# A change to a kernel

A Trainium2 kernel in Tile for eight cores. Each change is traced through the code before it is run; then its result is given, and at the end why.

## The inputs

From the reference program:

~~~python
kernel_name = 'mk_cond_resid_d4_seqx_r2_5446cb'
~~~

The reference program's inputs, by name, type and shape, before any split over the cores:

~~~text
x: bfloat16 [32, 128, 2048]
cond_128: bfloat16 [32, 128]
fside_S_0: bfloat16 [128]
L0_cond_weight: bfloat16 [128, 32, 9]
L0_cond_c_weight: bfloat16 [128, 128]
L1_cond_W0: bfloat16 [128, 128]
L1_cond_b0: bfloat16 [128]
L1_cond_W1: bfloat16 [128, 128]
L1_cond_b1: bfloat16 [128]
L1_cond_W2: bfloat16 [128, 8]
L1_cond_b2: bfloat16 [8]
L1_cond_weight: bfloat16 [8, 128, 128, 1]
L1_cond_bias_k: bfloat16 [8, 128]
L2_cond_W0: bfloat16 [128, 128]
L2_cond_b0: bfloat16 [128]
L2_cond_W1: bfloat16 [128, 128]
L2_cond_b1: bfloat16 [128]
L2_cond_W2: bfloat16 [128, 8]
L2_cond_b2: bfloat16 [8]
L2_cond_weight: bfloat16 [8, 128, 128, 1]
L2_cond_bias_k: bfloat16 [8, 128]
L3_cond_weight: bfloat16 [128, 32, 9]
L3_cond_c_weight: bfloat16 [128, 128]
~~~

## The kernel

This version passes the check below.

~~~python
from concourse import mybir
from concourse.libnrt import PhysicalAddress, logical_to_physical_core_id
import concourse.replica_groups as rg
BF = mybir.dt.bfloat16
F32 = mybir.dt.float32
ACT = mybir.ActivationFunctionType
ALU = mybir.AluOpType
AX = mybir.AxisListType
XA = 104
Z_CUTS = [0, 102, 307, 512]
PIECES = [(0, Z_CUTS[k], Z_CUTS[k + 1]) for k in range(3)] + [(b, lo, hi) for b in (1, 2, 3) for lo, hi in ((0, 255), (255, 512))]
EARLY, LATE = ((0,), (1,), (2, 3), (4, 5, 6, 7)), ((0,), (1, 2, 3), (4, 5, 6, 7))
PLAN = [(EARLY, (1, 1, 1, 1))] + [(EARLY, (1, 1, 2, 3))] * 6 + [(LATE, (1, 1, 2)), (LATE, (1, 1, 1))]
JOBS = []
for i, (b, lo, hi) in enumerate(PIECES):
    for cores, n in zip(*PLAN[i]):
        cuts = [lo + (hi - lo) * k // n for k in range(n + 1)]
        JOBS += [(cores, i, b, c0, c1) for c0, c1 in zip(cuts, cuts[1:])]
REMOTE = [j for j, job in enumerate(JOBS) if job[0] != (0,)]
def store_order():
    ready = [0.0, 2.9, 7.6, 12.6, 17.4, 23.0, 28.9, 32.8, 35.9]
    links = {0: (0.0, 0.0), 1: (1.0, 0.002), 3: (1.0, 0.0124), 7: (1.5, 0.021)}
    free = dict.fromkeys(links, 0.0)
    order = []
    for j, (cores, i, b, m0, m1) in enumerate(JOBS):
        lag, rate = links[cores[-1]]
        free[cores[-1]] = max(free[cores[-1]], ready[i]) + rate * (m1 - m0)
        order.append((free[cores[-1]] + lag + 4.0 * (i == 8 and cores == (1, 2, 3)), i, cores, j))
    return [t[-1] for t in sorted(order)]
ENG = mybir.EngineType
def input_shard_spec():
    b = ("core_a", "core_b", "hbm")
    return {"x": (b, None, None), "cond_128": (b, None)}
def kernel(tc, ins, outs):
    nc = tc.nc
    out = outs[0]
    NB = 4
    with (
        tc.sbuf_pool(name="const", bufs=1) as cp,
        tc.sbuf_pool(name="work", bufs=2) as wp,
        tc.psum_pool(name="psm", bufs=8) as psm,
        nc.allow_non_contiguous_dma(reason="small transposed loads"),
    ):
      with tc.manual_schedule(engines={ENG.PE, ENG.DVE, ENG.Activation, ENG.Pool, ENG.SP}):
        V_, A_ = "V", "A"
        cT = cp.tile([128, NB], BF, name="cT")
        W0 = [cp.tile([128, 128], BF, name=f"W0_{l}") for l in (0, 1)]
        W1 = [cp.tile([128, 128], BF, name=f"W1_{l}") for l in (0, 1)]
        KW = [cp.tile([128, 8, 128], BF, name=f"KW_{l}") for l in (0, 1)]
        br0 = [cp.tile([1, 128], BF, name=f"br0_{l}") for l in (0, 1)]
        br1 = [cp.tile([1, 128], BF, name=f"br1_{l}") for l in (0, 1)]
        bk = [cp.tile([128, 128], BF, name=f"bk_{l}") for l in (0, 1)]
        W2 = cp.tile([128, 2, 8], BF, name="W2")
        b2 = cp.tile([1, 2, 8], BF, name="b2")
        b2x = cp.tile([1, 2, 128], BF, name="b2x")
        W2x = cp.tile([128, 2, 128], BF, name="W2x")
        h2p = cp.tile([128, 24], BF, name="h2p")
        onep = cp.tile([1, 24], BF, name="onep")
        craw = [cp.tile([128, 288], BF, name=f"craw{i}") for i in range(2)]
        cw = [cp.tile([128, 128], BF, name=f"cw{i}") for i in range(2)]
        frow = cp.tile([1, 128], BF, name="frow")
        xs = [cp.tile([128, 2048], BF, name=f"x{b}") for b in range(NB)]
        ident = cp.tile([128, 128], BF, name="ident")
        ones = cp.tile([1, 128], BF, name="ones")
        onesm = cp.tile([128, 128], BF, name="onesm")
        warm = cp.tile([128, 512], BF, name="warm")
        dummy = cp.tile([128, 8], F32, name="dummy")
        wpad = [cp.tile([128, 16, 32], BF, name=f"wpad{i}") for i in range(2)]
        E = cp.tile([128, 2, 4, 16], BF, name="E")
        xp = [cp.tile([128, 4, 514], BF, name=f"xp{i}") for i in range(2)]
        x3 = [cp.tile([128, 4, 514], BF, name=f"x3{i}") for i in range(2)]
        yt = [cp.tile([128, 4, 512], BF, name=f"y{i}") for i in range(2)]
        eyes = cp.tile([128, 32], BF, name="eyes")
        R = cp.tile([128, 16], BF, name="R")
        irep = cp.tile([128, 4, 128], BF, name="irep")
        TT = [cp.tile([128, 12, 128], BF, name=f"TT{i}") for i in range(2)]
        VB = cp.tile([128, 8], F32, name="VB")
        Z = [cp.tile([128, 2048], BF, name=f"z{b}") for b in range(NB)]
        L = lambda l, n: ins[f"L{l + 1}_cond_{n}"]
        def load(eng, t, s):
            eng.dma_start(out=t, in_=s)
        nc.vector.memset(ident[:], 0.0)
        nc.vector.memset(warm[:], 0.0)
        nc.vector.memset(dummy[:], 0.0)
        nc.scalar.activation(out=dummy[:, 0:4], in_=dummy[:, 4:8], func=ACT.Gelu)
        row = lambda l, n: L(l, n)[:].unsqueeze(0)
        for t, l, n in ((br0, 0, "b0"), (br0, 1, "b0"), (br1, 0, "b1")):
            load(nc.gpsimd, t[l][:], row(l, n))
        load(nc.gpsimd, craw[0][:], ins["L0_cond_weight"][:, :, :].rearrange("o i t -> o (i t)"))
        load(nc.gpsimd, b2[:, 0, :], row(0, "b2"))
        pair = lambda t: t[:].rearrange("p (l x) -> p l x", x=12)[:, :, 0:4]
        nc.vector.memset(h2p[:], 0.0)
        nc.vector.memset(onep[:], 0.0)
        nc.vector.memset(pair(onep), 1.0)
        nc.vector.memset(ones[:], 1.0)
        nc.vector.memset(onesm[:], 1.0)
        for i in (0, 1):
            nc.vector.memset(wpad[i][:], 0.0)
            nc.vector.memset(bk[i][:], 0.0)
        nc.gpsimd.affine_select(out=ident[:], in_=ident[:], compare_op=ALU.not_equal, fill=1.0, base=0,
                                pattern=[[-1, 128]], channel_multiplier=1)
        for l in (0, 1):
            load(nc.gpsimd, bk[l][0:128:16, :], L(l, "bias_k")[:, :])
        load(nc.sync, cT[:], ins["cond_128"][:, :].rearrange("b d -> d b"))
        for l in (0, 1):
            load(nc.sync, W0[l][:], L(l, "W0")[:, :])
        for l in (0, 1):
            load(nc.sync, W1[l][:], L(l, "W1")[:, :])
        load(nc.sync, br1[1][:], row(1, "b1"))
        for l in (0, 1):
            load(nc.sync, W2[:, l, :], L(l, "W2")[:, :])
        load(nc.sync, b2[:, 1, :], row(1, "b2"))
        kw = lambda l: load(nc.sync, KW[l][:], L(l, "weight")[:, :, :, :].rearrange("k (r j) i one -> (k r) j (i one)", j=8))
        load(nc.sync, xs[0][:, 0:4 * XA], ins["x"][0, :, 0:4 * XA])
        kw(0)
        kw(1)
        load(nc.sync, cw[0][:], ins["L0_cond_c_weight"][:, :])
        load(nc.sync, cw[1][:], ins["L3_cond_c_weight"][:, :])
        load(nc.sync, craw[1][:], ins["L3_cond_weight"][:, :, :].rearrange("o i t -> o (i t)"))
        load(nc.sync, frow[:], ins["fside_S_0"][:].unsqueeze(0))
        load(nc.sync, xs[0][:, 4 * XA:2048], ins["x"][0, :, 4 * XA:2048])
        for b in (1, 2, 3):
            load(nc.sync, xs[b][:], ins["x"][b])
        for t in xp + x3:
            nc.vector.memset(t[:, :, 0:514:513], 0.0)
        with nc.allow_low_precision("exact 0/1 sum"):
            nc.vector.reduce_sum(out=eyes[:], in_=ident[:].rearrange("p (g i) -> p i g", g=4), axis=AX.X)
            nc.vector.reduce_sum(out=R[:], in_=ident[:].rearrange("p (k r) -> p r k", k=8), axis=AX.X)
        held = []
        def evac(e, o, i, bias=None):
            if e == V_:
                if bias is None:
                    nc.vector.tensor_copy(out=o, in_=i)
                else:
                    nc.vector.tensor_scalar(out=o, in0=i, scalar1=bias, scalar2=None, op0=ALU.add)
            elif bias is None:
                nc.scalar.copy(out=o, in_=i)
            else:
                nc.scalar.activation(out=o, in_=i, func=ACT.Identity, bias=bias)
        def fill_a(i, eng=nc.vector):
            eng.tensor_copy(out=wpad[i][:, 3:12, :], in_=craw[i][:].rearrange("o (i t) -> o t i", t=9))
        def fill_b(i, eng=nc.vector):
            eng.tensor_tensor(out=wpad[i][:, 7, :], in0=wpad[i][:, 7, :], in1=eyes[:], op=ALU.add)
        def taps(ps, i, q, ks):
            for k in ks:
                si = 3 - q + 4 * k
                nc.tensor.matmul(ps[:, 128 * k:128 * k + 128], lhsT=wpad[i][:, si:si + 4, :], rhs=ident[:],
                                 start=True, stop=True)
        def taps_out(ps, i, q, e):
            return e, TT[i][:, 3 - q:12 - q:4, :], ps[:, 0:384].rearrange("p (a b) -> p a b", a=3)
        def toeplitz(i, q, e, hold=False):
            ps = psm.tile([128, 512], F32, name="ps_m")
            taps(ps, i, q, range(3))
            args = taps_out(ps, i, q, e)
            held.append(args) if hold else evac(*args)
        cwT = cp.tile([128, 2, 128], BF, name="cwT")
        def context_turn(e):
            ps = psm.tile([128, 512], F32, name="ps_m")
            for i in (0, 1):
                nc.tensor.matmul(ps[:, 128 * i:128 * i + 128], lhsT=cw[i][:], rhs=ident[:], start=True, stop=True)
            evac(e, cwT[:].rearrange("d i o -> d (i o)"), ps[:, 0:256])
        def context_side():
            ps = psm.tile([128, 512], F32, name="ps_m")
            nc.tensor.matmul(ps[:, 0:8], lhsT=frow[:], rhs=ones[:, 0:8], start=True, stop=False)
            return ps
        def context_acc(ps):
            for i in (0, 1):
                nc.tensor.matmul(ps[:, 4 * i:4 * i + 4], lhsT=cwT[:, i, :], rhs=cT[:], start=False, stop=(i == 1))
        def groups(n, sizes=None):
            if sizes is None:
                sizes = (4,) if n <= 128 else (2, 2) if n <= 256 else (1, 1, 1, 1)
            return [list(range(sum(sizes[:i]), sum(sizes[:i + 1]))) for i in range(len(sizes))]
        def conv(b, i, src, dst, m0, m1, engs, gs=range(4), sizes=None):
            n = m1 - m0
            for gi, ql in enumerate(groups(n, (2, 1, 1) if 128 < n <= 256 else sizes)):
                if gi not in gs:
                    continue
                ps = psm.tile([128, 512], F32, name="ps_m")
                for s, q in enumerate(ql):
                    for j in (-1, 0, 1):
                        for g in range(4):
                            sl = slice(32 * g, 32 * g + 32)
                            nc.tensor.matmul(ps[sl, s * n:s * n + n], lhsT=TT[i][:, 4 * j - q + 7, sl],
                                             rhs=src[:, g, 1 + m0 + j:1 + m1 + j], start=(j == -1), stop=(j == 1))
                evac(engs[gi % len(engs)], dst[:, ql[0]:ql[-1] + 1, m0:m1],
                     ps[:, 0:len(ql) * n].rearrange("p (q m) -> p q m", m=n), bias=VB[:, 4 * i + b:4 * i + b + 1])
        def stage_0(b, m0, m1, engs, **kw):
            conv(b, 0, xp[b % 2], yt[b % 2], m0, m1, engs, **kw)
        def stage_3(b, m0, m1, engs, **kw):
            conv(b, 1, x3[b % 2], Z[b][:].rearrange("c (m q) -> c q m", q=4), m0, m1, engs, **kw)
        def quads(w, src, a0, a1, gs=range(4), sizes=None):
            n = a1 - a0
            for gi, gl in enumerate(groups(n, sizes)):
                if gi not in gs:
                    continue
                ps = psm.tile([128, 512], F32, name="ps_m")
                for s, g in enumerate(gl):
                    for p in range(4):
                        nc.tensor.matmul(ps[32 * p:32 * p + 32, s * n:s * n + n], lhsT=w[:, 32 * g:32 * g + 32],
                                         rhs=src[:, p, a0:a1], start=True, stop=True)
                yield gl, ps
        def stage_T(b, a0, a1, engs, gs=range(4), hold=False):
            n = a1 - a0
            for gi, (gl, ps) in enumerate(quads(ident, xs[b][:].rearrange("c (m p) -> c p m", p=4), a0, a1, gs)):
                args = (engs[gi % len(engs)], xp[b % 2][:, gl[0]:gl[-1] + 1, 1 + a0:1 + a1],
                        ps[:, 0:len(gl) * n].rearrange("p (g m) -> p g m", m=n))
                if hold:
                    held.append(args)
                else:
                    evac(*args)
        def stage_M(b, a0, a1, engs, mid=None):
            n = a1 - a0
            for gi, (gl, ps) in enumerate(quads(MT[:, b, :], yt[b % 2], a0, a1, sizes=(1, 1, 1, 1) if n > 128 else None)):
                if mid is not None:
                    mid()()
                e = engs[gi % len(engs)]
                if e == V_ and len(gl) > 1:
                    nc.vector.tensor_tensor(
                        out=x3[b % 2][:, gl[0]:gl[-1] + 1, 1 + a0:1 + a1],
                        in0=ps[:, 0:len(gl) * n].rearrange("p (g m) -> p g m", m=n),
                        in1=U[:, b, gl[0]:gl[-1] + 1].unsqueeze(2).to_broadcast([128, len(gl), n]), op=ALU.add)
                else:
                    for s, g in enumerate(gl):
                        evac(e, x3[b % 2][:, g, 1 + a0:1 + a1], ps[:, s * n:s * n + n], bias=U[:, b, g:g + 1])
        N1T = cp.tile([128, 4, 128], BF, name="N1T")
        A2T = cp.tile([128, 4, 128], BF, name="A2T")
        N1 = cp.tile([128, 4, 128], BF, name="N1")
        MT = cp.tile([128, 4, 128], BF, name="MT")
        UN = cp.tile([128, 4], BF, name="UN")
        U = cp.tile([128, 4, 4], F32, name="U")
        PA = [None, None]
        def maps_mix(l):
            PA[l] = psm.tile([128, 512], F32, name="ps_m")
            for j in range(8):
                nc.tensor.matmul(PA[l][:, 64 * j:64 * j + 64], lhsT=KW[l][:, j, :],
                                 rhs=E[:, l].rearrange("p b r -> p (b r)"), start=True, stop=True)
        def mix(l, b):
            return PA[l][:].rearrange("i (j b r) -> i b r j", j=8, b=4)[:, b]
        split = lambda t: t.rearrange("i (r j) -> i r j", j=8)
        def maps_norm_a(b):
            nc.vector.scalar_tensor_tensor(out=split(N1T[:, b, :]), in0=mix(0, b), scalar=rs[:, b:b + 1],
                                           in1=split(ident[:]), op0=ALU.mult, op1=ALU.add)
        def maps_norm_b(b):
            nc.scalar.activation(out=split(A2T[:, b, :]), in_=mix(1, b), func=ACT.Copy, scale=rs[:, 4 + b:5 + b])
        def maps_turn(b0, b1, e):
            pt = psm.tile([128, 512], F32, name="ps_m")
            n = 128 * (b1 - b0)
            for b in range(b0, b1):
                nc.tensor.matmul(pt[:, 128 * (b - b0):128 * (b - b0) + 128], lhsT=N1T[:, b, :], rhs=ident[:],
                                 start=True, stop=True)
            evac(e, N1[:, b0:b1, :].rearrange("p b i -> p (b i)"), pt[:, 0:n])
        def maps_compose(b0, b1, between=None):
            pm = psm.tile([128, 512], F32, name="ps_m")
            pu = psm.tile([128, 512], F32, name="ps_m")
            n = 128 * (b1 - b0)
            for b in range(b0, b1):
                c = slice(128 * (b - b0), 128 * (b - b0) + 128)
                nc.tensor.matmul(pm[:, c], lhsT=N1[:, b, :], rhs=A2T[:, b, :], start=True, stop=False)
                nc.tensor.matmul(pm[:, c], lhsT=N1[:, b, :], rhs=ident[:], start=False, stop=True)
            if between:
                held.append(pm[:, 0:n])
                between()
            else:
                nc.vector.tensor_copy(out=MT[:, b0:b1, :].rearrange("p b i -> p (b i)"), in_=pm[:, 0:n])
            for b in range(b0, b1):
                nc.tensor.matmul(pu[:, b:b + 1], lhsT=A2T[:, b, :], rhs=abb[:, b:b + 1], start=True, stop=False)
                nc.tensor.matmul(pu[:, b:b + 1], lhsT=ident[:], rhs=abb[:, 4 + b:5 + b], start=False, stop=True)
            nc.vector.tensor_copy(out=UN[:, b0:b1], in_=pu[:, b0:b1])
            return pu
        def maps_u(b0, b1, pu):
            for g in range(4):
                nc.tensor.matmul(pu[:, 16 + 4 * g + b0:16 + 4 * g + b1], lhsT=irep[:, g, :], rhs=UN[:, b0:b1],
                                 start=True, stop=True)
            return lambda: nc.vector.tensor_copy(out=U[:, b0:b1, :].rearrange("p b g -> p g b"),
                                                 in_=pu[:, 16:32].rearrange("p (g b) -> p g b", b=4)[:, :, b0:b1])
        wps = psm.tile([128, 512], F32, name="ps_m")
        def filler(*ns):
            for n in ns:
                nc.tensor.matmul(wps[:, 0:n], lhsT=warm[:, 0:128], rhs=warm[:, 0:n], start=True, stop=True)
        filler(512, 512, 512, 512, 512)
        def mlp_layer(W, br, rhs, h):
            ps = psm.tile([128, 512], F32, name="ps_m")
            for l in (0, 1):
                nc.tensor.matmul(ps[:, 4 * l:4 * l + 4], lhsT=W[l][:], rhs=rhs[l], start=True, stop=False)
                nc.tensor.matmul(ps[:, 4 * l:4 * l + 4], lhsT=br[l][:], rhs=ones[:, 0:4], start=False, stop=True)
            nc.scalar.activation(out=h, in_=ps[:, 0:8].rearrange("p (l b) -> p l b", l=2), func=ACT.Gelu)
        h1 = cp.tile([128, 2, 4], BF, name="h1")
        mlp_layer(W0, br0, [cT[:], cT[:]], h1[:])
        filler(512)
        h2 = pair(h2p)
        mlp_layer(W1, br1, [h1[:, 0, :], h1[:, 1, :]], h2)
        filler(512)
        nc.scalar.activation(out=dummy[:, 0:4], in_=h2[:, 0, :], func=ACT.Exp)
        fill_a(0)
        pst = psm.tile([128, 512], F32, name="ps_m")
        taps(pst, 0, 0, (0,))
        hw = cp.tile([128, 2, 4, 8], BF, name="hw")
        nc.vector.tensor_tensor(out=hw[:], in0=h2.unsqueeze(3).to_broadcast([128, 2, 4, 8]),
                                in1=W2[:].unsqueeze(2).to_broadcast([128, 2, 4, 8]), op=ALU.mult)
        psl = psm.tile([128, 512], F32, name="ps_m")
        pso = psm.tile([128, 512], F32, name="ps_m")
        lv = psl[:, 0:64].rearrange("p (c k) -> p c k", k=8)
        for t, w, eng in ((W2, W2x, nc.vector), (b2, b2x, nc.gpsimd)):
            eng.tensor_copy(out=w[:].rearrange("d l (k r) -> d l k r", k=8),
                            in_=t[:].unsqueeze(3).to_broadcast([t.shape[0], 2, 8, 16]))
        fill_b(0)
        nc.tensor.matmul(psl[:, 0:64], lhsT=onesm[:], rhs=hw[:].rearrange("p l b k -> p (l b k)"), start=True, stop=False)
        nc.tensor.matmul(psl[:, 0:64], lhsT=ones[:], rhs=b2[:].unsqueeze(2).to_broadcast([1, 2, 4, 8]), start=False, stop=True)
        for t, rhs in ((W2x, h2p), (b2x, onep)):
            if t is b2x:
                taps(pst, 0, 0, (2,))
            for l in (0, 1):
                nc.tensor.matmul(pso[:, 0:8], lhsT=t[:, l, :], rhs=rhs[:, 8 * l:8 * l + 8],
                                 start=(t is W2x and l == 0), stop=(t is b2x and l == 1))
        taps(pst, 0, 0, (1,))
        held.append(taps_out(pst, 0, 0, A_))
        stage_T(0, 0, XA, (A_,), hold=True)
        toeplitz(0, 1, V_, hold=True)
        mx = cp.tile([128, 8], F32, name="mx")
        lg = cp.tile([128, 8, 9], F32, name="lg")
        ex = cp.tile([128, 8, 9], F32, name="ex")
        eob = cp.tile([128, 8], BF, name="eob")
        sm = cp.tile([128, 8], F32, name="sm")
        rs = cp.tile([128, 8], F32, name="rs")
        abb = cp.tile([128, 8], BF, name="abb")
        abn = cp.tile([128, 8], F32, name="abn")
        nc.vector.reduce_max(out=mx[:], in_=lv, axis=AX.X)
        nc.vector.tensor_tensor(out=lg[:, :, 0:8], in0=lv, in1=mx[:].unsqueeze(2).to_broadcast([128, 8, 8]), op=ALU.subtract)
        nc.vector.tensor_tensor(out=lg[:, :, 8], in0=pso[:, 0:8], in1=mx[:], op=ALU.subtract)
        nc.scalar.activation(out=ex[:], in_=lg[:], func=ACT.Exp)
        evac(*held[0])
        evac(*held[1])
        nc.vector.tensor_tensor(out=E[:].rearrange("p l b r -> p (l b) r"), in0=ex[:, :, 8:9].to_broadcast([128, 8, 16]),
                                in1=R[:].unsqueeze(1).to_broadcast([128, 8, 16]), op=ALU.mult)
        nc.gpsimd.tensor_copy(out=eob[:], in_=ex[:, :, 8])
        nc.gpsimd.tensor_copy(out=irep[:].rearrange("c g (p o) -> c g p o", p=4),
                              in_=ident[:].rearrange("c (g o) -> c g o", g=4).unsqueeze(2).to_broadcast([128, 4, 4, 32]))
        fill_a(1, nc.gpsimd)
        fill_b(1, nc.gpsimd)
        nc.vector.reduce_sum(out=sm[:], in_=ex[:, :, 0:8], axis=AX.X)
        nc.vector.reciprocal(out=rs[:], in_=sm[:])
        AV, VA = (A_, V_), (V_, A_)
        Y1 = Z_CUTS[2] + 1
        X1 = Y1 + 1
        maps_mix(0)
        evac(*held[2])
        held.clear()
        toeplitz(0, 2, A_)
        maps_mix(1)
        maps_norm_a(0)
        maps_turn(0, 1, V_)
        maps_norm_b(0)
        context_turn(V_)
        toeplitz(0, 3, A_)
        psb = psm.tile([128, 512], F32, name="ps_m")
        for l in (0, 1):
            nc.tensor.matmul(psb[:, 4 * l:4 * l + 4], lhsT=bk[l][:], rhs=eob[:, 4 * l:4 * l + 4], start=True, stop=True)
        pss = context_side()
        def between():
            context_acc(pss)
            nc.vector.tensor_copy(out=VB[:], in_=pss[:, 0:8])
            nc.vector.tensor_tensor(out=abn[:], in0=psb[:, 0:8], in1=rs[:], op=ALU.mult)
            nc.vector.tensor_copy(out=abb[:, 0:4], in_=abn[:, 0:4])
            nc.vector.tensor_tensor(out=abb[:, 4:8], in0=abn[:, 0:4], in1=abn[:, 4:8], op=ALU.add)
            nc.vector.tensor_copy(out=MT[:, 0, :], in_=held.pop())
            stage_0(0, 0, XA - 1, (A_,), sizes=(2, 2))
        pu0 = maps_compose(0, 1, between)
        for q in (0, 1):
            toeplitz(1, q, A_)
        maps_u(0, 1, pu0)()
        stage_M(0, 0, XA - 1, (V_,))
        for q in (2, 3):
            toeplitz(1, q, (V_, A_)[q - 2])
        stage_T(0, XA, X1, VA)
        stage_3(0, 0, XA - 2, AV, sizes=(2, 2))
        stage_0(0, XA - 1, Y1, VA)
        stage_M(0, XA - 1, Y1, AV)
        stage_T(0, X1, 512, VA)
        stage_T(1, 0, 257, VA, gs=(0, 1))
        maps_norm_a(1)
        maps_norm_b(1)
        stage_3(0, Z_CUTS[1], Z_CUTS[2], AV)
        stage_0(0, Y1, 512, VA)
        maps_turn(1, 2, A_)
        stage_T(1, 0, 257, VA, gs=(2, 3))
        pu1 = maps_compose(1, 2)
        stage_M(0, Y1, 512, VA)
        stage_0(1, 0, 256, AV, gs=(0,))
        stage_3(0, Z_CUTS[2], 512, AV)
        maps_u(1, 2, pu1)()
        stage_0(1, 0, 256, AV, gs=(1, 2))
        stage_T(1, 257, 512, VA)
        stage_M(1, 0, 256, VA)
        stage_T(2, 0, 512, VA, gs=(0,))
        stage_0(1, 256, 512, AV, gs=(0,))
        stage_3(1, 0, 255, AV)
        stage_0(1, 256, 512, AV, gs=(1, 2))
        stage_T(2, 0, 512, AV, gs=(1, 2, 3))
        stage_M(1, 256, 512, VA)
        stage_0(2, 0, 256, AV, gs=(0,))
        maps_norm_a(2)
        maps_norm_b(2)
        stage_3(1, 255, 512, AV)
        maps_turn(2, 3, A_)
        stage_0(2, 0, 256, AV, gs=(1, 2))
        pu2 = maps_compose(2, 3)
        stage_T(3, 0, 512, AV, gs=(0, 1))
        maps_u(2, 3, pu2)()
        stage_M(2, 0, 256, VA)
        stage_0(2, 256, 512, AV, gs=(0,))
        stage_3(2, 0, 255, AV)
        maps_norm_a(3)
        maps_norm_b(3)
        stage_0(2, 256, 512, AV, gs=(1, 2))
        stage_T(3, 0, 512, AV, gs=(2, 3))
        stage_M(2, 256, 512, VA)
        maps_turn(3, 4, A_)
        stage_0(3, 0, 256, AV, gs=(0,))
        stage_3(2, 255, 512, AV, gs=(0, 1))
        pu3 = maps_compose(3, 4)
        stage_0(3, 0, 256, AV, gs=(1, 2))
        stage_3(2, 255, 512, AV, gs=(2, 3))
        maps_u(3, 4, pu3)()
        stage_M(3, 0, 256, VA)
        stage_0(3, 256, 512, AV)
        stage_3(3, 0, 255, AV)
        stage_M(3, 256, 512, VA)
        stage_3(3, 255, 512, AV)
        recv = {j: cp.tile([128, len(JOBS[j][0]), 4 * (JOBS[j][4] - JOBS[j][3])], BF, name=f"r{j}") for j in REMOTE}
        outr = out.rearrange("(r b) c n -> b c r n", b=NB)
        with tc.collective(replica_groups=[list(range(8))], shared_outs=[recv[j][:] for j in REMOTE],
                           sems=len(REMOTE)) as cc:
            sem = dict(zip(REMOTE, cc.sems))
            for arm in tc.SwitchCoreId([mybir.EngineType.Pool, mybir.EngineType.SP], n=128):
                r = arm.logical % 8
                tphys = logical_to_physical_core_id(arm.logical - r)
                pa = PhysicalAddress.from_phys(tphys)
                if r == 0:
                    cc.wait_entry_barrier(synchronizes=[recv[REMOTE[0]][:]])
                    for j in store_order():
                        cores, i, b, m0, m1 = JOBS[j]
                        if j in sem:
                            cc.wait_inc(sem[j], sum(8 if c > 3 else 16 for c in cores), acquire=[recv[j][:]])
                            nc.sync.dma_start(out=outr[b, :, cores[0]:cores[-1] + 1, 4 * m0:4 * m1], in_=recv[j][:])
                        else:
                            nc.sync.dma_start(out=out[b, :, 4 * m0:4 * m1], in_=Z[b][:, 4 * m0:4 * m1])
                else:
                    mask = rg.get_dma_mask_from_physical(arm.pa.phys, tphys)
                    for j in REMOTE:
                        cores, i, b, m0, m1 = JOBS[j]
                        if r in cores:
                            cc.remote_dma(recv[j][:, r - cores[0], :], Z[b][:, 4 * m0:4 * m1], remote_sem=sem[j],
                                          pid=pa.pnc, routing_id=pa.rid, dma_engine_mask=mask)
~~~

## The check

Each version is built for the chip and then run in the instruction-level simulator with its race detector on. The run must end, and the outputs must be finite and agree with the reference within bounds. A version can fail by a data race, a semaphore race, a deadlock, NaN or inf, wrong values, a read of memory that it has not written, or a refusal by the build. The simulator fills memory that was never written with NaN and refuses most reads of bytes that still belong to an earlier tile. Tile gives a tile its slot at its first write; tiles of one tag take their slots in the order in which the code first writes them, while other ready work may be reordered; a deadlock over slots is found when the kernel is built.

## Change 1, to the kernel above

~~~diff
--- before.py
+++ after.py
@@ -6,11 +6,11 @@
 ACT = mybir.ActivationFunctionType
 ALU = mybir.AluOpType
 AX = mybir.AxisListType
-XA = 104
-Z_CUTS = [0, 102, 307, 512]
-PIECES = [(0, Z_CUTS[k], Z_CUTS[k + 1]) for k in range(3)] + [(b, lo, hi) for b in (1, 2, 3) for lo, hi in ((0, 255), (255, 512))]
+XA = 206
+Z_CUT = XA - 2
+PIECES = [(0, 0, Z_CUT), (0, Z_CUT, 512)] + [(b, lo, hi) for b in (1, 2, 3) for lo, hi in ((0, 255), (255, 512))]
 EARLY, LATE = ((0,), (1,), (2, 3), (4, 5, 6, 7)), ((0,), (1, 2, 3), (4, 5, 6, 7))
-PLAN = [(EARLY, (1, 1, 1, 1))] + [(EARLY, (1, 1, 2, 3))] * 6 + [(LATE, (1, 1, 2)), (LATE, (1, 1, 1))]
+PLAN = [(EARLY, (1, 1, 2, 3)), (EARLY, (1, 1, 2, 4))] + [(EARLY, (1, 1, 2, 3))] * 4 + [(LATE, (1, 1, 2)), (LATE, (1, 1, 1))]
 JOBS = []
 for i, (b, lo, hi) in enumerate(PIECES):
     for cores, n in zip(*PLAN[i]):
@@ -18,14 +18,14 @@
         JOBS += [(cores, i, b, c0, c1) for c0, c1 in zip(cuts, cuts[1:])]
 REMOTE = [j for j, job in enumerate(JOBS) if job[0] != (0,)]
 def store_order():
-    ready = [0.0, 2.9, 7.6, 12.6, 17.4, 23.0, 28.9, 32.8, 35.9]
+    ready = [0.0, 4.6, 9.6, 14.4, 19.9, 25.8, 29.7, 32.8]
     links = {0: (0.0, 0.0), 1: (1.0, 0.002), 3: (1.0, 0.0124), 7: (1.5, 0.021)}
     free = dict.fromkeys(links, 0.0)
     order = []
     for j, (cores, i, b, m0, m1) in enumerate(JOBS):
         lag, rate = links[cores[-1]]
         free[cores[-1]] = max(free[cores[-1]], ready[i]) + rate * (m1 - m0)
-        order.append((free[cores[-1]] + lag + 4.0 * (i == 8 and cores == (1, 2, 3)), i, cores, j))
+        order.append((free[cores[-1]] + lag + 4.0 * (i == len(PIECES) - 1 and cores == (1, 2, 3)), i, cores, j))
     return [t[-1] for t in sorted(order)]
 ENG = mybir.EngineType
 def input_shard_spec():
@@ -314,7 +314,7 @@
                                  start=(t is W2x and l == 0), stop=(t is b2x and l == 1))
         taps(pst, 0, 0, (1,))
         held.append(taps_out(pst, 0, 0, A_))
-        stage_T(0, 0, XA, (A_,), hold=True)
+        stage_T(0, 0, XA, (A_, V_), hold=True)
         toeplitz(0, 1, V_, hold=True)
         mx = cp.tile([128, 8], F32, name="mx")
         lg = cp.tile([128, 8, 9], F32, name="lg")
@@ -340,14 +340,13 @@
         nc.vector.reduce_sum(out=sm[:], in_=ex[:, :, 0:8], axis=AX.X)
         nc.vector.reciprocal(out=rs[:], in_=sm[:])
         AV, VA = (A_, V_), (V_, A_)
-        Y1 = Z_CUTS[2] + 1
-        X1 = Y1 + 1
         maps_mix(0)
-        evac(*held[2])
-        held.clear()
+        evac(*held[3])
         toeplitz(0, 2, A_)
         maps_mix(1)
         maps_norm_a(0)
+        evac(*held[2])
+        held.clear()
         maps_turn(0, 1, V_)
         maps_norm_b(0)
         context_turn(V_)
@@ -363,30 +362,26 @@
             nc.vector.tensor_copy(out=abb[:, 0:4], in_=abn[:, 0:4])
             nc.vector.tensor_tensor(out=abb[:, 4:8], in0=abn[:, 0:4], in1=abn[:, 4:8], op=ALU.add)
             nc.vector.tensor_copy(out=MT[:, 0, :], in_=held.pop())
-            stage_0(0, 0, XA - 1, (A_,), sizes=(2, 2))
+            stage_0(0, 0, XA - 1, AV)
         pu0 = maps_compose(0, 1, between)
         for q in (0, 1):
             toeplitz(1, q, A_)
         maps_u(0, 1, pu0)()
-        stage_M(0, 0, XA - 1, (V_,))
+        stage_M(0, 0, XA - 1, AV)
         for q in (2, 3):
             toeplitz(1, q, (V_, A_)[q - 2])
-        stage_T(0, XA, X1, VA)
-        stage_3(0, 0, XA - 2, AV, sizes=(2, 2))
-        stage_0(0, XA - 1, Y1, VA)
-        stage_M(0, XA - 1, Y1, AV)
-        stage_T(0, X1, 512, VA)
+        stage_T(0, XA, 512, VA)
+        stage_3(0, 0, Z_CUT, AV)
+        stage_0(0, XA - 1, 512, VA)
         stage_T(1, 0, 257, VA, gs=(0, 1))
+        stage_M(0, XA - 1, 512, AV)
         maps_norm_a(1)
         maps_norm_b(1)
-        stage_3(0, Z_CUTS[1], Z_CUTS[2], AV)
-        stage_0(0, Y1, 512, VA)
+        stage_T(1, 0, 257, VA, gs=(2, 3))
         maps_turn(1, 2, A_)
-        stage_T(1, 0, 257, VA, gs=(2, 3))
+        stage_3(0, Z_CUT, 512, AV)
         pu1 = maps_compose(1, 2)
-        stage_M(0, Y1, 512, VA)
         stage_0(1, 0, 256, AV, gs=(0,))
-        stage_3(0, Z_CUTS[2], 512, AV)
         maps_u(1, 2, pu1)()
         stage_0(1, 0, 256, AV, gs=(1, 2))
         stage_T(1, 257, 512, VA)
~~~

### Trace

1. Hunks in order.
 - Constants: `XA` 104→206, `Z_CUTS` replaced by `Z_CUT = 204`, nine pieces become eight, `PLAN` reshaped. Touches `JOBS`, `REMOTE`, the `recv` tiles, the semaphore count and the split of the `xs[0]` load.
 - `store_order`: eight `ready` values, last piece named by `len(PIECES) - 1`.
 - Held `stage_T(0, 0, XA, ...)`: engines `(A_, V_)`; touches `held` indices and tag `ps_m`.
 - `Y1`, `X1` removed; `held[3]` evacuated first, `held[2]` after `maps_norm_a(0)`.
 - Batch 0 goes in two parts: `xp[0]`, `yt[0]`, `x3[0]`, `Z[0]` ranges; batch 1's turn and `stage_T` calls move.

2. Names. Does any line still use `Z_CUTS`, `Y1` or `X1`? Their uses were the pieces, three `stage_3` calls and the `stage_T/0/M` calls of batch 0; every one is in a minus line. `AV` and `VA` are set before `maps_mix(0)`, so `between()`, called later, finds `AV`. Closed.

3. Job tables. `PLAN` has 1+1+4+2 = 8 entries, `PIECES` 2+6 = 8, `ready` 8. Piece 0, cores 4–7: cuts 0, 68, 136, 204. Piece 1: cuts 204, 281, 358, 435, 512 for cores 4–7, and 204, 358, 512 for cores 2–3. Both end at their piece's end, and the pieces of batch 0 join at 204. Remote jobs: 6+7+24+3+2 = 42, formerly 3+36+3+2 = 44, so fewer semaphores are asked for.

4. Space. Each piece costs 7 remote cores × 4 × length × 2 bytes whatever its cuts, so `recv` totals 4·512·8·7 = 114688 bytes per partition before and after. There are two fewer tiles. No other SBUF tile changes size. The other tiles add up to about 84 KB, so the sum near 199000 stays well under the usable bytes, about 208 KiB.

5. Held indices. With n = 206, `groups` gives (2, 2), so `stage_T` appends two entries.
 - `held[0]`: `pst`, on ACT.
 - `held[1]`: groups 0–1, on ACT.
 - `held[2]`: groups 2–3, on DVE.
 - `held[3]`: Toeplitz q = 1, on DVE.
 The code evacuates 0 and 1 after the exponential, 3 after `maps_mix(0)`, 2 after `maps_norm_a(0)`, and then clears. Each goes out once, and `held` is empty when `maps_compose` appends `pm[:, 0:n]`, so `held.pop()` in `between()` returns that. Both engines may read PSUM, as the Trainium skill's PSUM page states. Closed.

6. PSUM slots, eight for tag `ps_m`. Does the extra held tile close a slot cycle? When Toeplitz q = 1 is first written the live tiles are `pst`, `psl`, `pso`, two from `stage_T`, and itself: six, since `wps` and both MLP tiles have had their last access. By `maps_mix(0)` the code has already issued the reads of `psl`, `pso`, `pst` and the first turn tile. That leaves the second turn tile, Toeplitz q = 1 and `PA[0]`: three. Toeplitz q = 2 and `PA[1]` follow with at most four live.
 The delayed `held[2]` read sits on DVE behind `maps_norm_a(0)`, which needs only `PA[0]`, `rs` and `ident`. `PA[0]` needs no slot from `held[2]`. So PE can reach it, and no cycle forms.
 At `pm` the live tiles are `PA[0]`, `PA[1]`, `psb`, `pss`, `pm`: five. In `between()`, `pss`, `psb` and then `pm` are read before `stage_0` begins, and `pu` takes its slot at its first write, after that. Later conv and turn tiles are evacuated as each is filled, over `PA[0]`, `PA[1]` and one `pu`. Closed.

7. Bank width. Two groups of 206 are 412 fp32; conv with n = 205 or 204 uses sizes (2, 1, 1), at most 410. `stage_T(0, 206, 512)` has n = 306, `stage_0` and `stage_M` n = 307, `stage_3` n = 308: one group per tile, under 512. Nothing crosses a bank.

8. Accumulation in the two-q conv tile. The second q's `start=True` clears bits over bank × quadrant. The loop finishes all three j of the first q before it, so the first sum is complete, and only its bits, not its data, are cleared. Each g writes its own 32-partition quadrant. Closed.

9. Column ranges of the first part.
 - Load: `xs[0][:, 0:824]`; the turn's last element read is 4·205+3 = 823.
 - The turn writes `xp[0]` columns 1..206; the memset writes 0 and 513.
 - `stage_0(0, 0, 205)` reads 0..206. Groups 2–3 come from the DVE evacuation, which precedes `maps_compose`, so all four groups are there.
 - `stage_M(0, 0, 205)` reads `yt[0]` 0..204 and writes `x3[0]` 1..205.
 - `stage_3(0, 0, 204)` reads `x3[0]` 0..205. Exact fit, with column 0 from the memset.

10. Second part. `stage_T(0, 206, 512)` writes 207..512. `stage_0(0, 205, 512)` reads 205..513, all written. `stage_M(0, 205, 512)` comes after it and writes 206..512. `stage_3(0, 204, 512)` reads 204..513 and fills `Z[0]` from column 816 to 2048, where the first part stopped. No gap.

11. `stage_M` operands. With n above 128 the sizes are (1, 1, 1, 1), so DVE takes `tensor_scalar` with `U[:, b, g:g+1]` and ACT takes Identity with the same bias. `U` for batch 0 is written by `maps_u(0, 1, pu0)()` just before, `MT[:, 0, :]` in `between()`. `VB` is written before `stage_0`. All `TT[0]` taps precede it, and `toeplitz(1, q)` for all four q precedes the first `stage_3`. Closed.

12. Batch 1 moves. `xp[1]` is filled for groups 0–1, then 2–3, both before `stage_0(1, 0, 256)`, which reads 0..257; the turn wrote 1..257. `maps_turn(1, 2)` follows `maps_norm_a(1)`, and `maps_compose(1, 2)` follows both norms. Reuse of `xp[0]` by batch 2 comes after the last batch 0 `stage_0`, and Tile orders that overwrite behind the reads.

13. Collective. Sender and receiver both walk the same `JOBS`; each remote job has its own `sem[j]` and `recv[j]`. The wait sums 16 per core up to 3 and 8 above, which the new cuts do not touch. A 128-partition destination keeps its leading dimension. Core 0's waits gate only its own stores; no sender waits on those stores, so any permutation from `store_order` terminates. Outgoing jobs for core 4 are 3+4+12+2+1 = 22, the former count exactly.

14. Weighing. No fault was found. The riskiest new access is `stage_0(0, 0, XA - 1, AV)` reading column 206 of `xp[0]` in groups 2–3. It closes with `evac(*held[2])` before `held.clear()`. The forecast is a pass.

Verdict before the run: it passes the check (chance of passing: 94 in 100).

### Result

The version passed the check.

## Why change 1 passed

A near version read memory that it had not written, or went out of bounds:

~~~text
concourse.bass_interp.WorkerFailure: Worker process crashed during simulation: 1 (exit code 1), 2 (exit code 1), 3 (exit code 1), 4 (exit code 1), 5 (exit code 1), 6 (exit code 1), 7 (exit code 1), 8 (exit code 1)
Worker 1 raised RuntimeError: Attempt to read data for sbuf tensor TT0_150 (id: 51) accessed memory that's uninitialized
(The other workers' errors are in this exception's `raised`, and on stderr.)
~~~

From that version to this one:

~~~diff
--- before.py
+++ after.py
@@ -315,5 +315,5 @@
         taps(pst, 0, 0, (1,))
         held.append(taps_out(pst, 0, 0, A_))
-        stage_T(0, 0, XA, (A_,), hold=True)
+        stage_T(0, 0, XA, (A_, V_), hold=True)
         toeplitz(0, 1, V_, hold=True)
         mx = cp.tile([128, 8], F32, name="mx")
@@ -342,9 +342,10 @@
         AV, VA = (A_, V_), (V_, A_)
         maps_mix(0)
-        evac(*held[2])
-        held.clear()
+        evac(*held[3])
         toeplitz(0, 2, A_)
         maps_mix(1)
         maps_norm_a(0)
+        evac(*held[2])
+        held.clear()
         maps_turn(0, 1, V_)
         maps_norm_b(0)
~~~

With `XA = 206`, `stage_T(0, 0, XA, ..., hold=True)` has n = 206, so `groups` takes the sizes (2, 2) and the call appends two entries to `held`, not one. The list becomes: 0 the `taps_out(pst, 0, 0, A_)` entry, 1 and 2 the two halves of the turn, 3 the entry of `toeplitz(0, 1, V_, hold=True)`. The easiest break is an entry that is never evacuated.

The near version evacuates 0, 1 and `held[2]`, then calls `held.clear()`. Entry 3 is dropped, so `TT[0][:, 2:11:4, :]`, the q = 1 taps, is never written. The conv of `stage_0` reads `TT[i][:, 4 * j - q + 7, sl]`, which at q = 1 is index 2, 6 or 10. That fits the message's uninitialized read of `TT0_150`; the message names only the tensor, but the evacuations for q = 0, 2 and 3 write every other index of `TT[0]`, so these three are the ones left unwritten.

The passing version adds `evac(*held[3])` before `toeplitz(0, 2, A_)` and keeps `evac(*held[2])` ahead of `held.clear()`, so every held tile reaches its destination before `between()` runs `stage_0(0, 0, XA - 1, AV)`. The rule comes from the code: each held entry must be evacuated once before the clear.

On a chip. No chip run of this version is shown, and a pass in the simulator leaves that open.

The trace in hindsight. The forecast was right. Step 5 decided it by listing four entries and their four evacuations; the near version's message confirms what the missing one does. Step 14 ranked `evac(*held[2])` as the closing line; the near version has that one and fails for lack of `held[3]`, though both are needed.

Step 2 is false at "three `stage_3` calls": only two `stage_3` calls use `Z_CUTS`, and the first one of batch 0, `stage_3(0, 0, XA - 2, AV, sizes=(2, 2))`, names only `XA`. Its conclusion stands, since every use of the removed names is in a minus line. Step 13's count for core 4 holds: the former count is 1+18+2+1 = 22. Step 3's remote-job sums, 42 and formerly 44, are also right.

Step 4's "about 84 KB" was not itemised, so its total is an estimate. The pass settles its space doubt and step 6's slot doubt at build.

To carry over. When a wider range makes a helper append more deferred evacuations to a list, recount the entries and check that every index is evacuated before the list is cleared and before its destination is read.
